# A change to a kernel

A Trainium2 kernel in raw Bass. Each change is traced through the code before it is run; then its result is given, and at the end why.

## The kernel

This version passes the check below. Parts that the changes do not touch are left out, as marked.

~~~python
from contextlib import ExitStack
import concourse.bass as bass
from concourse import mybir
F32 = mybir.dt.float32
F32R = mybir.dt.float32r
ALU = mybir.AluOpType
ACT = mybir.ActivationFunctionType
AX_X = mybir.AxisListType.X
P = 128
EPS = 1e-5
def cross_attention(nc, x, ctx, w_text, b_text, w_audio, b_audio, w_out, b_out,
                    g1, beta1, g2, beta2, g_out, beta_out, out):
    B, L, D = x.shape
    _, S, DA = ctx.shape
    H = w_text.shape[1]
    KD, KA, KH = D // P, DA // P, H // P
    SCALE = float(H) ** -0.5
    assert D == H == 4 * P and DA % P == 0 and S < P
    T = 2
    ROWS = T * P
    STEPS = B * L // ROWS
    PER_BATCH = L // ROWS
    BS = B * S
    KEYS = [(at, min(P, BS - at)) for at in range(0, BS, P)]
    SW = S + 3
    SC = S + 1
    X_AT, X_ROW = 16, D + 32
    B_AT = 512 - P - SW
    QUAD_AT, QUAD_W = B_AT + SW - 1, D + 2
    LIN_B, SCORE_B, NX_B = SW - 1, 0, S
    LIN_A, SCORE_A, NX_A = 0, 1, S + 1
    WIDTH = [SW + D] + [D - k * P + SW for k in range(1, KD)]
    OFFSET = [sum(WIDTH[:k]) for k in range(KD)]
    Y_AT = [OFFSET[0] + SW] + OFFSET[1:]
    COLS = sum(WIDTH)
    FEAT_AT = [OFFSET[0]] + [OFFSET[k] + D - k * P for k in range(1, KD)]
    SCORE_AT = [FEAT_AT[0] + SCORE_B] + [FEAT_AT[k] + SCORE_A for k in range(1, KD)]
    LIN_AT = [FEAT_AT[0] + LIN_B] + [FEAT_AT[k] + LIN_A for k in range(1, KD)]
    NX_AT = [FEAT_AT[0] + NX_B] + [FEAT_AT[k] + NX_A for k in range(1, KD)]
    with ExitStack() as stack:
        def sb(name, shape, dt=F32):
            return stack.enter_context(nc.sbuf_tensor(name, shape, dt))
        def sem(name):
            return stack.enter_context(nc.semaphore(name))
        psT = stack.enter_context(nc.psum_tensor("psT", [P, 512], F32))
        psY = stack.enter_context(nc.psum_tensor("psY", [P, T, 1024], F32))
        psE = stack.enter_context(nc.psum_tensor("psE", [P, 512], F32))
        psO = stack.enter_context(nc.psum_tensor("psO", [P, 512], F32))
        psD = stack.enter_context(nc.psum_tensor("psD", [P, 512], F32))
        B_BANK = (psY[:, 0, 0:512], psY[:, 1, 0:512])
        A_BANK = (psY[:, 0, 512:1024], psY[:, 1, 512:1024])
        ident = sb("ident", [P, P])
        proj_hi = sb("proj_hi", [P, B, COLS], F32R)
        proj_lo = sb("proj_lo", [P, B, COLS], F32R)
        val_hi = sb("val_hi", [P, B, H], F32R)
        val_lo = sb("val_lo", [P, B, H], F32R)
        score_c = sb("score_c", [P, B, SC])
        score_d = psD[:, 0:BS].rearrange("p (b s) -> p b s", b=B)
        floor = psD[:, BS:BS + 2 * T]
        gain = sb("gain", [P, H])
        shift = sb("shift", [P, H])
        neg_half = sb("neg_half", [P, 4])
# ... lines 63 to 67 left out
        sc_part = sb("sc_part", [P, T, SC])
        stat = sb("stat", [P, B, 2 * T])
        stat_eps = sb("stat_eps", [P, B, 2 * T])
        rstd = sb("rstd", [P, B, 2 * T])
        logits = sb("logits", [P, 2, T, S])
        neg_max = sb("neg_max", [P, B, T])
        prob = sb("prob", [P, 2, T, S])
        prob_sum = sb("prob_sum", [P, B, T])
        inv_sum = sb("inv_sum", [P, B, T])
        prob_hi = sb("prob_hi", [S, 2, T * P], F32R)
        prob_lo = sb("prob_lo", [S, 2, T * P], F32R)
        hid = sb("hid", [P, 2, T, H])
        shift2 = sb("shift2", [P, B, T])
        zs = sb("zs", [P, B, T, H])
        waste_dve = sb("waste_dve", [P, 4, H + 32], mybir.dt.bfloat16)
        waste_act = sb("waste_act", [P, 2, H], mybir.dt.bfloat16)
        VECS = (g1, g2, beta2, b_audio, beta1, b_text)
# ... lines 85 to 108 left out
        def borrow(where, n):
            used[where] += n
            assert used[where] <= room[where].shape[1]
            return room[where][:, used[where] - n:used[where]]
        values = borrow(0, B * H)
        vbuf = values[:, 0:len(KEYS) * H].rearrange("p (n h) -> p n h", n=len(KEYS))
# ... lines 115 to 121 left out
        diag = borrow(1, BS)
        assert len(KEYS) <= KA
        vb_hi = wa[:, 0:len(KEYS), :].bitcast(F32R)
        wt = xs_rows[:, 0:2, :, X_AT:X_AT + D].rearrange("p b t d -> p (b t) d")
        wo = xs_rows[:, 2:4, :, X_AT:X_AT + D].rearrange("p b t d -> p (b t) d")
        assert KH * D == B * H
        wtT_hi, wtT_lo = val_hi, val_lo
        wt_loaded = [sem(f"wt_loaded{k}") for k in range(KD)]
        wa_loaded = sem("wa_loaded")
        wo_loaded = [sem(f"wo_loaded{n}") for n in range(2)]
        ctx_loaded, vec_loaded = sem("ctx_loaded"), sem("vec_loaded")
        bt_loaded, bo_loaded = sem("bt_loaded"), sem("bo_loaded")
        gs_loaded, t_copied = sem("gs_loaded"), sem("t_copied")
# ... lines 135 to 148 left out
        wo_hi_ready, wo_ready, val_placed = sem("wo_hi_ready"), sem("wo_ready"), sem("val_placed")
        vsum_ready, vmean_ready = sem("vsum_ready"), sem("vmean_ready")
        val_psum, val_ready, val_hi_ready, val_lo_ready = sem("val_psum"), sem("val_ready"), sem("val_hi_ready"), sem("val_lo_ready")
# ... lines 152 to 154 left out
        W_BANK = (psT[:], B_BANK[0], psD[:], psO[:])
        V_BANK = (A_BANK[0], A_BANK[1], B_BANK[1], psE[:])
        VAL_BANK = (psT[:], B_BANK[0], A_BANK[1])
        KSQ = (kSq0, A_BANK[1][:, 0:BS], B_BANK[1][:, 0:BS], psE[:, 0:BS])
        M_BANK = (B_BANK[0], A_BANK[0], psO[:], A_BANK[1])
        C_BANK, D_BANK = psE[:], psD[:]
# ... lines 161 to 166 left out
        rstd_ready = sem("rstd_ready")
        logits_ready = sem("logits_ready")
        max_ready = sem("max_ready")
        prob_ready = sem("prob_ready")
        inv_ready, probT_psum = sem("inv_ready"), sem("probT_psum")
        prob_hi_ready, prob_lo_ready = sem("prob_hi_ready"), sem("prob_lo_ready")
        mix_psum, hid_ready, sq_ready = sem("mix_psum"), sem("hid_ready"), sem("sq_ready")
        shift2_ready = sem("shift2_ready")
        z_ready, zg_ready, out_ready = sem("z_ready"), sem("zg_ready"), sem("out_ready")
        LAST = STEPS - 1
        GAIN_P, SHIFT_P, MIX_P = psT[:], B_BANK[0], A_BANK[1]
        gain_p_ready, shift_p_ready, early_gain, gained_ready, out_tail = sem("gain_p_ready"), sem("shift_p_ready"), sem("early_gain"), sem("gained_ready"), sem("out_tail")
        SEGMENTS = sum(1 for at, w in KEYS for q in range(B) if max(q * S, at) < min((q + 1) * S, at + w))
        f32 = lambda ap: ap.bitcast(F32)
        def pipeline(eng, body, first):
            for b in range(1, B):
                body(b, 0, lambda lag, b=b: b - lag >= 0)
            for k in range(1, first):
                for b in range(B):
                    body(b, k, lambda lag, s=k * B + b: s - lag >= 0)
            with eng.Fori(first, STEPS // B) as i:
                for b in range(B):
                    body(b, i, lambda lag: True)
            body(0, STEPS // B, lambda lag: lag > 0)
        assert T == 2 and B == 4
        def wait_if_positive(eng, s, per, i, const):
            value = per * B * i + const
            if isinstance(i, int) and value <= 0:
                return
            eng.wait_ge(s, value)
        block = stack.enter_context(nc.Block())
        @block.sync
        def _(sp):
            wt_rows = w_text.rearrange("(k p) h -> p k h", p=P)
            for k in range(2):
                sp.dma_start(wt[:, k, :], wt_rows[:, k, :]).then_inc(wt_loaded[k], 16)
            sp.dma_start(cx, ctx.rearrange("b s d -> s b d")).then_inc(ctx_loaded, 16)
            for k in range(2, KD):
                sp.dma_start(wt[:, k, :], wt_rows[:, k, :]).then_inc(wt_loaded[k], 16)
            sp.dma_start(wa[:], w_audio.rearrange("(k p) h -> p k h", p=P)).then_inc(wa_loaded, 16)
            wo_rows = w_out.rearrange("(k p) h -> p k h", p=P)
            sp.wait_ge(wt_loaded[2], 16)
            for n in range(2):
                sp.dma_start(wo[:, 2 * n:2 * n + 2, :], wo_rows[:, 2 * n:2 * n + 2, :]).then_inc(wo_loaded[n], 16)
            def copy_gram(k):
                at, n = Y_AT[k], D - k * P
                for buf, made in ((proj_hi, g_hi), (proj_lo, g_lo)):
                    sp.wait_ge(made, k + 1)
                    one = f32(buf[:, 0:1, at:at + n])
                    sp.dma_start(f32(buf[:, 1:B, at:at + n]), one.to_broadcast([P, B - 1, n])).then_inc(t_copied, 16)
            def body(b, i, live):
                if live(0):
                    if isinstance(i, int) and i == 0:
                        if b == 0:
                            sp.wait_ge(wtT_psum, KH)
                            sp.wait_ge(lin_ready, 2)
                        if b == 1:
                            copy_gram(0)
                            sp.wait_ge(lin_ready, KD)
                        if b == 2:
                            for k in range(1, KD):
                                copy_gram(k)
                            sp.wait_ge(wo_ready, KH)
                    for t in range(T):
                        wait_if_positive(sp, hid_ready, T, i, T * (b - B) + t + 1)
                        src = x[b, bass.ds(i * ROWS, ROWS), :].rearrange("(p t) d -> p t d", t=T)[:, t, :]
                        sp.dma_start(xs[:, b, t, :], src).then_inc(x_loaded[b][t], 16)
                if isinstance(i, int) and (i, b) == (0, B - 1):
                    sp.wait_ge(m_psum, KD)
                    for n, (at, w) in enumerate(KEYS):
                        for made, src, dst in ((val_hi_ready, f32(vb_hi), val_hi), (val_lo_ready, vbuf, val_lo)):
                            sp.wait_ge(made, n + 1)
                            for q in range(B):
                                lo, hi = max(q * S, at), min((q + 1) * S, at + w)
                                if lo < hi:
                                    sp.dma_start(f32(dst[lo - q * S:hi - q * S, q, :]), src[lo - at:hi - at, n, :]).then_inc(val_placed, 16)
                if live(6):
                    q, j = (b - 6) % B, i + (b - 6) // B
                    wait_if_positive(sp, out_ready, T, i, T * (b - 6) + T)
                    dst = out[q, bass.ds(j * ROWS, ROWS), :].rearrange("(p t) d -> p t d", t=T)
                    sp.dma_start(dst, zs[:, q, :, :]).then_inc(out_stored[q], 16)
            for b in range(B):
                body(b, 0, lambda lag, b=b: b - lag >= 0)
# ... lines 250 to 256 left out
            for q, t, done, count in ((LAST - 2, 0, out_ready, T * (LAST - 2) + 1), (LAST - 1, 0, out_tail, 1),
                                      (LAST - 1, 1, out_tail, 2), (LAST, 0, out_tail, 3),
                                      (LAST - 2, 1, out_ready, T * (LAST - 2) + 2), (LAST, 1, out_tail, 4)):
                sp.wait_ge(done, count)
                dst = out[q % B, bass.ds(q // B * ROWS, ROWS), :].rearrange("(p t) d -> p t d", t=T)[:, t, :]
                sp.dma_start(dst, zs[:, q % B, t, :]).then_inc(out_stored[q % B], 16)
            for b in range(B):
                sp.wait_ge(out_stored[b], 16 * (PER_BATCH + (1 if b >= B - 3 else 0)))
        @block.gpsimd
        def _(pool):
            nc.gpsimd.memset(ident[:], 1.0).then_inc(pool_own, 1)
            nc.gpsimd.memset(mean_of, 1.0 / H).then_inc(ones_ready, 1)
            nc.gpsimd.memset(ones, 1.0).then_inc(ones_ready, 1)
# ... lines 270 to 285 left out
            def keys_lo(k):
                pool.wait_ge(vT_ready, k + 1)
                pool.wait_ge(vT_hi_ready, k + 1)
                nc.gpsimd.tensor_tensor(vT_lo[:, k, :], vT[:, k, :], f32(vT_hi[:, k, :]), ALU.subtract).then_inc(vT_lo_ready, 1)
            def out_lo(k):
                pool.wait_ge(wo_hi_ready, k + 1)
                nc.gpsimd.tensor_tensor(wo_lo[:, k, :], wo[:, k, :], f32(wo_hi[:, k, :]), ALU.subtract).then_inc(wo_ready, 1)
            keys_lo(0)
            out_lo(0)
# ... lines 295 to 315 left out
            def gain_of(b, i, t, lag):
                q = (b - lag) % B
                wait_if_positive(pool, z_ready, T, i, T * (b - lag) + t + 1)
                nc.gpsimd.tensor_tensor(zs[:, q, t, :], zs[:, q, t, :], gain[:], ALU.mult).then_inc(zg_ready, 1)
            def shift_of(b, i, t, lag):
                q = (b - lag) % B
                wait_if_positive(pool, zg_ready, T, i, T * (b - lag) + t + 1)
                nc.gpsimd.tensor_tensor(zs[:, q, t, :], zs[:, q, t, :], shift[:], ALU.add).then_inc(out_ready, 1)
            def body(b, i, live):
                if live(2) or live(4):
                    wait_if_positive(pool, stat_ready, 1, i, b - 1)
                    nc.gpsimd.tensor_tensor(rstd[:, b, :], stat_eps[:, b, :], neg_half[:], ALU.pow).then_inc(rstd_ready, 1)
                if live(4):
                    q = (b - 4) % B
                    wait_if_positive(pool, rstd_ready, 1, i, b - 1)
                    nc.gpsimd.tensor_tensor(shift2[:, q, :], sc[:, q, :, S], rstd[:, b, T:2 * T], ALU.mult).then_inc(shift2_ready, 1)
                if live(5):
                    gain_of(b, i, 1, 5)
                    shift_of(b, i, 1, 5)
                if isinstance(i, int) and i == STEPS // B:
                    pool.wait_ge(early_gain, 1)
                    nc.gpsimd.tensor_tensor(zs[:, b, 0, :], zs[:, b, 0, :], shift[:], ALU.add).then_inc(out_ready, 1)
                elif live(4):
                    gain_of(b, i, 0, 4)
                    shift_of(b, i, 0, 4)
            pipeline(pool, body, 2)
            def root(n, q, at, w):
                pool.wait_ge(stat_ready, n)
                nc.gpsimd.tensor_tensor(rstd[:, q, at:at + w], stat_eps[:, q, at:at + w], neg_half[:, 0:w], ALU.pow).then_inc(rstd_ready, 1)
            def mean_shift(n, j):
                pool.wait_ge(rstd_ready, n)
                nc.gpsimd.tensor_tensor(shift2[:, j % B, :], sc[:, j % B, :, S], rstd[:, j % B, T:2 * T], ALU.mult).then_inc(shift2_ready, 1)
            root(STEPS, (LAST + 2) % B, 0, 2 * T)
            mean_shift(STEPS, LAST - 2)
            def late_gain(j, t):
                pool.wait_ge(z_ready, T * j + t + 1)
                nc.gpsimd.tensor_tensor(zs[:, j % B, t, :], zs[:, j % B, t, :], gain[:], ALU.mult).then_inc(zg_ready, 1)
            def late_shift(j, t):
                pool.wait_ge(zg_ready, T * j + t)
                nc.gpsimd.tensor_tensor(zs[:, j % B, t, :], zs[:, j % B, t, :], shift[:], ALU.add).then_inc(out_ready, 1)
# ... lines 356 to 364 left out
        def _(act):
# ... lines 366 to 369 left out
            def load_row(row, v, loaded):
                act.dma_start(row[:], v.rearrange("(a h) -> a h", a=1).to_broadcast([P, H])).then_inc(loaded, 16)
            def text_sum(n, k):
                act.wait_ge(wt_loaded[k], 16)
                act.wait_ge(act_own, n + 1)
                nc.scalar.activation(waste_act[:, 0, :], wt[:, k, :], ACT.Copy, scale=-1.0 / H,
                                     accum_out=sums[:, k:k + 1]).then_inc(act_own, 1)
            def audio(k):
                act.wait_ge(vT_psum, k + 1)
                for dst, made in ((vT, vT_ready), (vT_hi, vT_hi_ready)):
                    nc.scalar.activation(dst[:, k, :], V_BANK[k][:, 0:BS], ACT.Identity,
                                         bias=vec_cols[:, 3 * KH + k:3 * KH + k + 1]).then_inc(made, 1)
            nc.scalar.activation(mean_r, mean_of, ACT.Copy).then_inc(mean_r_ready, 1)
            def out_hi(n):
                act.wait_ge(wo_loaded[n], 16)
                for k in (2 * n, 2 * n + 1):
                    nc.scalar.activation(wo_hi[:, k, :], wo[:, k, :], ACT.Copy).then_inc(wo_hi_ready, 1)
# ... lines 387 to 405 left out
            def t_hi(k):
                act.wait_ge(g_psum, k + 1)
                for at, n, skip in ((Y_AT[k], P, 0), (Y_AT[k] + P, D - (k + 1) * P, P))[:KD - k]:
                    last = nc.scalar.activation(proj_hi[:, 0, at:at + n], W_BANK[k][:, skip:skip + n], ACT.Copy,
                                                scale=1.0 if skip == 0 else 2.0)
                last.then_inc(g_hi, 1)
# ... lines 412 to 418 left out
            def value_hi(n):
                w = KEYS[n][1]
                act.wait_ge(vmean_ready, n + 1)
                nc.scalar.activation(vb_hi[0:w, n, :], vbuf[0:w, n, :], ACT.Identity, bias=vmean[0:w, 1, n:n + 1]).then_inc(val_hi_ready, 1)
            for k in range(KH):
                act.wait_ge(kn_ready, k + 1)
                nc.scalar.activation(kT[:, k, :], kT[:, k, :], ACT.Identity,
                                     bias=vec_cols[:, 2 * KH + k:2 * KH + k + 1]).then_inc(kT_ready, 1)
                if k >= 1:
                    act.wait_ge(kT_ready, k)
                    nc.scalar.activation(kg_hi[:, k - 1, :], kT[:, k - 1, :], ACT.Copy, scale=g1s[:, k - 1:k]).then_inc(kg_hi_ready, 1)
            act.wait_ge(kT_ready, KH)
            nc.scalar.activation(kg_hi[:, KH - 1, :], kT[:, KH - 1, :], ACT.Copy, scale=g1s[:, KH - 1:KH]).then_inc(kg_hi_ready, 1)
            def hi_part(b, i, t):
                wait_if_positive(act, xT_psum, T, i, T * b + t + 1)
                wait_if_positive(act, proj_psum, T, i, T * (b - 2) + t + 1)
                nc.scalar.activation(x_hi[:, b % 2, t, :], psT[:], ACT.Copy).then_inc(x_hi_ready, 1)
            hi_part(0, 0, 0)
            act.wait_ge(cd_rows_psum, 1)
            nc.scalar.activation(cd_rows[:], C_BANK[0:2, 0:BS], ACT.Copy).then_inc(cd_rows_ready, 1)
            hi_part(0, 0, 1)
            for k in range(KD):
                act.wait_ge(m_psum, k + 1)
                nc.scalar.activation(proj_hi[:, :, SCORE_AT[k]:SCORE_AT[k] + S],
                                     M_BANK[k][:, 0:BS].rearrange("p (b s) -> p b s", b=B), ACT.Copy).then_inc(m_hi, 1)
                if k < len(KEYS):
                    value_hi(k)
            def square(b, i, t):
                q = (b - 3) % B
                wait_if_positive(act, hid_ready, T, i, T * (b - 3) + t + 1)
                wait_if_positive(act, sq_ready, T, i, T * (b - 4) + t + 1)
                nc.scalar.activation(waste_act[:, t, :], hid[:, (b - 3) % 2, t, :], ACT.Square,
                                     bias=sc[:, q, t, S:S + 1],
                                     accum_out=stat[:, (b + 1) % B, T + t:T + t + 1]).then_inc(sq_ready, 1)
            def normalise(b, i, t):
                q = (b - 4) % B
                wait_if_positive(act, shift2_ready, 1, i, b - 3)
                stored = i + (b - 4) // B
                if t == 0 and (not isinstance(stored, int) or stored > 0):
                    act.wait_ge(out_stored[q], 16 * stored)
                nc.scalar.activation(zs[:, q, t, :], hid[:, b % 2, t, :], ACT.Identity,
                                     bias=shift2[:, q, t:t + 1], scale=rstd[:, b, T + t:T + t + 1]).then_inc(z_ready, 1)
            def exponentials(b, i):
                q = (b - 2) % B
                wait_if_positive(act, max_ready, 1, i, b - 1)
                wait_if_positive(act, probT_psum, 1, i, b - 3)
                for t in range(T):
                    nc.scalar.activation(prob[:, b % 2, t, :], logits[:, b % 2, t, :], ACT.Exp,
                                         bias=neg_max[:, q, t:t + 1],
                                         accum_out=prob_sum[:, q, t:t + 1]).then_inc(prob_ready, 1)
            def prob_round(b, i):
                wait_if_positive(act, probT_psum, 1, i, b - 1)
                wait_if_positive(act, mix_psum, T, i, T * (b - 4) + T)
                nc.scalar.activation(prob_hi[:, b % 2, :], psE[0:S, 0:T * P], ACT.Copy).then_inc(prob_hi_ready, 1)
            def body(b, i, live):
                if live(0):
                    hi_part(b, i, 0)
                else:
                    params(GAIN_P, gain, x_lo_ready, T * STEPS, gain_p_ready)
                if live(3):
                    square(b, i, 0)
                if live(4):
                    normalise(b, i, 0)
                if live(2):
                    exponentials(b, i)
                if live(0):
                    hi_part(b, i, 1)
                if live(2):
                    prob_round(b, i)
                if live(3):
                    square(b, i, 1)
                if live(4):
                    normalise(b, i, 1)
            def params(where, row, freed, count, made):
                act.wait_ge(freed, count)
                nc.scalar.activation(where, row[:], ACT.Copy).then_inc(made, 1)
            pipeline(act, body, 1)
            END = STEPS // B
            params(SHIFT_P, shift, quad_ready, T * LAST + 1, shift_p_ready)
            normalise(1, END, 0)
            exponentials(1, END)
            prob_round(1, END)
            square(1, END, 0)
            square(1, END, 1)
            normalise(1, END, 1)
            for t in range(T):
                square(2, END, t)
        @block.vector
        def _(dve):
            own = [0]
            def link(ins):
                own[0] += 1
                ins.then_inc(dve_own, 1)
                dve.wait_ge(dve_own, own[0])
            def centre_text(n):
                k = 2 * n
                dve.wait_ge(wt_loaded[k], 16)
                link(nc.vector.reduce_sum(sums[:, 8 + k:9 + k], wt[:, k, :], axis=AX_X))
                link(nc.vector.tensor_scalar(sums[:, k:k + 1], sums[:, 8 + k:9 + k], -1.0 / H, None, ALU.mult))
                nc.vector.tensor_scalar(wt[:, k, :], wt[:, k, :], sums[:, k:k + 1], None, ALU.add).then_inc(wc_ready, 1)
                dve.wait_ge(act_own, n + 2)
                nc.vector.tensor_scalar(wt[:, k + 1, :], wt[:, k + 1, :], sums[:, k + 1:k + 2], None, ALU.add).then_inc(wc_ready, 1)
            centre_text(0)
            centre_text(1)
            dve.wait_ge(vec_psum, 1)
            nc.vector.tensor_copy(vec_cols[:], psE[:, 0:len(VECS) * KH]).then_inc(vec_ready, 1)
            for k in range(KH):
                dve.wait_ge(wtT_hi_ready, k + 1)
                nc.vector.tensor_tensor(wtT_lo[:, k, :], W_BANK[k], f32(wtT_hi[:, k, :]), ALU.subtract).then_inc(wtT_lo_ready, 1)
            dve.wait_ge(bt_loaded, 16)
            link(nc.vector.reduce_sum(sums[:, 4:5], bt_rows[:], axis=AX_X))
            link(nc.vector.tensor_scalar(sums[:, 5:6], sums[:, 4:5], -1.0 / H, None, ALU.mult))
            nc.vector.tensor_scalar(bt_rows[:], bt_rows[:], sums[:, 5:6], None, ALU.add).then_inc(bc_ready, 1)
            dve.wait_ge(vec_ready, 1)
            nc.vector.scalar_tensor_tensor(cd_cols[:, :, 0], vec_cols[:, 5 * KH:6 * KH], sums[:, 5:6], g1s, ALU.add, ALU.mult).then_inc(cd_cols_ready, 1)
            nc.vector.tensor_scalar(cd_cols[:, :, 1], vec_cols[:, 4 * KH:5 * KH], SCALE, None, ALU.mult).then_inc(cd_cols_ready, 1)
            def linear(k):
                nc.vector.tensor_tensor_reduce(out=waste_dve[:, k, 0:H], in0=wt[:, k, :], in1=bt_rows[:], scale=2.0, scalar=0.0,
                                               op0=ALU.mult, op1=ALU.add, accum_out=lin[:, k:k + 1]).then_inc(lin_ready, 1)
# ... lines 538 to 541 left out
            def t_lo(k):
                dve.wait_ge(g_hi, k + 1)
                for at, n, skip in ((Y_AT[k], P, 0), (Y_AT[k] + P, D - (k + 1) * P, P))[:KD - k]:
                    last = nc.vector.scalar_tensor_tensor(proj_lo[:, 0, at:at + n], W_BANK[k][:, skip:skip + n],
                                                          1.0 if skip == 0 else 2.0, f32(proj_hi[:, 0, at:at + n]),
                                                          ALU.mult, ALU.subtract)
                last.then_inc(g_lo, 1)
            def lo_part(b, i, t):
                wait_if_positive(dve, x_hi_ready, T, i, T * b + t + 1)
                nc.vector.tensor_tensor(x_lo[:, b % 2, t, :], psT[:], f32(x_hi[:, b % 2, t, :]),
                                        ALU.subtract).then_inc(x_lo_ready, 1)
            dve.wait_ge(mean_psum, 1)
            for k in range(KH):
                nc.vector.tensor_tensor(kT[:, k, :], vT[:, k, :], A_BANK[0][:, 0:BS], ALU.subtract).then_inc(kc_ready, 1)
            t_lo(0)
            for k in range(1, KH):
                dve.wait_ge(ksq_ready, k + 1)
                if k > 1:
                    dve.wait_ge(ksqsum_ready, k - 1)
                nc.vector.tensor_tensor(kSqSum, kSq0 if k == 1 else kSqSum, KSQ[k], ALU.add).then_inc(ksqsum_ready, 1)
            link(nc.vector.memset(kvar[:], 1.0))
            t_lo(1)
# ... lines 564 to 580 left out
            def value(n):
                w = KEYS[n][1]
                dve.wait_ge(val_psum, n + 1)
                nc.vector.tensor_tensor_reduce(out=vbuf[0:w, n, :], in0=VAL_BANK[n][0:w, :], in1=bo_rows[0:w, :], scale=1.0, scalar=0.0,
                                               op0=ALU.add, op1=ALU.add, accum_out=vmean[0:w, 0, n:n + 1]).then_inc(val_ready, 1)
                dve.wait_ge(val_ready, n + 1)
                nc.vector.tensor_scalar(vmean[0:w, 1, n:n + 1], vmean[0:w, 0, n:n + 1], -1.0 / H, None, ALU.mult).then_inc(vmean_ready, 1)
            def value_lo(n):
                w = KEYS[n][1]
                dve.wait_ge(val_hi_ready, n + 1)
                nc.vector.scalar_tensor_tensor(vbuf[0:w, n, :].bitcast(F32R), vbuf[0:w, n, :], vmean[0:w, 1, n:n + 1],
                                               f32(vb_hi[0:w, n, :]), ALU.add, ALU.subtract).then_inc(val_lo_ready, 1)
# ... lines 593 to 599 left out
            for k in range(KH):
                dve.wait_ge(kg_hi_ready, k + 1)
                nc.vector.scalar_tensor_tensor(kg_lo[:, k, :], kT[:, k, :], g1s[:, k:k + 1], f32(kg_hi[:, k, :]),
                                               ALU.mult, ALU.subtract).then_inc(kg_lo_ready, 1)
            value(2)
            lo_part(0, 0, 0)
            lo_part(0, 0, 1)
            dve.wait_ge(dve_own, own[0])
            for k in range(KD):
                dve.wait_ge(m_hi, k + 1)
                dst = slice(SCORE_AT[k], SCORE_AT[k] + S)
                nc.vector.tensor_tensor(proj_lo[:, :, dst], M_BANK[k][:, 0:BS].rearrange("p (b s) -> p b s", b=B),
                                        f32(proj_hi[:, :, dst]), ALU.subtract).then_inc(m_lo, 1)
                if k == 0:
                    dve.wait_ge(cd_psum, 1)
                    nc.vector.tensor_copy(score_c[:, :, 0:S], C_BANK[:, 0:BS].rearrange("p (b s) -> p b s", b=B)).then_inc(cd_ready, 1)
                    dve.wait_ge(cd_psum, 2)
                    link(nc.vector.memset(floor, H * EPS))
# ... lines 618 to 620 left out
            def part_of_scores(b, i, t):
                q = (b - 1) % B
                wait_if_positive(dve, projB_psum, T, i, T * (b - 1) + t + 1)
                nc.vector.tensor_tensor(sc_part[:, t, :], psY[:, t, B_AT:B_AT + SC], score_c[:, q, :], ALU.add).then_inc(part_ready, 1)
            def scores_and_quad(b, i, t):
                q = (b - 1) % B
                wait_if_positive(dve, proj_psum, T, i, T * (b - 1) + t + 1)
                wait_if_positive(dve, part_ready, T, i, T * (b - 1) + t + 1)
                at = 512 + D - P + SCORE_A
                nc.vector.tensor_tensor(sc[:, q, t, :], psY[:, t, at:at + SC], sc_part[:, t, :], ALU.add).then_inc(sc_ready, 1)
                nc.vector.tensor_tensor_reduce(out=waste_dve[:, t, 0:QUAD_W], in0=psY[:, t, QUAD_AT:QUAD_AT + QUAD_W],
                                               in1=xs_rows[:, q, t, X_AT - 1:X_AT + D + 1], scale=1.0, scalar=sums[:, 6:7],
                                               op0=ALU.mult, op1=ALU.add,
                                               accum_out=stat[:, (b + 1) % B, t:t + 1]).then_inc(quad_ready, 1)
            def guard(b, i, live):
                if live(2):
                    wait_if_positive(dve, quad_ready, T, i, T * (b - 2) + T)
                wait_if_positive(dve, sq_ready, T, i, T * (b - 4) + T)
                nc.vector.scalar_tensor_tensor(stat_eps[:, b, :], stat[:, b, :], H * EPS, floor, ALU.add, ALU.max).then_inc(stat_ready, 1)
            def residual(b, i, t, mixed=None):
                q = (b - 3) % B
                wait_if_positive(dve, mix_psum, T, i, T * (b - 3) + t + 1)
                wait_if_positive(dve, inv_ready, 1, i, b - 2)
                wait_if_positive(dve, z_ready, T, i, T * (b - 5) + t + 1)
                nc.vector.scalar_tensor_tensor(hid[:, (b - 3) % 2, t, :], psO[:] if mixed is None else mixed, inv_sum[:, q, t:t + 1],
                                               xs[:, q, t, :], ALU.mult, ALU.add).then_inc(hid_ready, 1)
            def shifted_logits(b, i):
                q = (b - 2) % B
                wait_if_positive(dve, rstd_ready, 1, i, b - 1)
                wait_if_positive(dve, sc_ready, T, i, T * (b - 2) + T)
                wait_if_positive(dve, prob_ready, T, i, T * (b - 4) + T)
                for t in range(T):
                    nc.vector.scalar_tensor_tensor(logits[:, b % 2, t, :], sc[:, q, t, 0:S], rstd[:, b, t:t + 1],
                                                   score_d[:, q, :], ALU.mult, ALU.add).then_inc(logits_ready, 1)
                wait_if_positive(dve, logits_ready, T, i, T * (b - 2) + T)
                nc.vector.reduce_max(neg_max[:, q, :], logits[:, b % 2, :, :], axis=AX_X, negate=True).then_inc(max_ready, 1)
            def inverse_sum(b, i):
                q = (b - 2) % B
                wait_if_positive(dve, prob_ready, T, i, T * (b - 2) + T)
                nc.vector.reciprocal(inv_sum[:, q, :], prob_sum[:, q, :]).then_inc(inv_ready, 1)
            def prob_rest(b, i):
                wait_if_positive(dve, prob_hi_ready, 1, i, b - 1)
                nc.vector.tensor_tensor(prob_lo[:, b % 2, :], psE[0:S, 0:T * P], f32(prob_hi[:, b % 2, :]),
                                        ALU.subtract).then_inc(prob_lo_ready, 1)
            def body(b, i, live):
                if live(2) or live(4):
                    guard(b, i, live)
                if live(3):
                    residual(b, i, 0)
                if live(0):
                    lo_part(b, i, 0)
                if live(2):
                    shifted_logits(b, i)
                if live(1):
                    part_of_scores(b, i, 0)
                    scores_and_quad(b, i, 0)
                if live(3):
                    residual(b, i, 1)
                if live(0):
                    lo_part(b, i, 1)
                if live(2):
                    inverse_sum(b, i)
                    if not live(0):
                        dve.wait_ge(gain_p_ready, 1)
                        wait_if_positive(dve, z_ready, T, i, T * (b - 4) + 1)
                        nc.vector.tensor_tensor(zs[:, b, 0, :], zs[:, b, 0, :], GAIN_P, ALU.mult).then_inc(early_gain, 1)
                    prob_rest(b, i)
                if live(1):
                    part_of_scores(b, i, 1)
                    scores_and_quad(b, i, 1)
            def gained(j, t):
                q = j % B
                dve.wait_ge(hid_ready, T * j + t + 1)
                dve.wait_ge(out_stored[q], 16 * (PER_BATCH - 1))
                nc.vector.scalar_tensor_tensor(zs[:, q, t, :], hid[:, j % 2, t, :], sc[:, q, t, S:S + 1], GAIN_P,
                                               ALU.add, ALU.mult).then_inc(gained_ready, 1)
            def scaled(j, t, roots, gains):
                q = j % B
                dve.wait_ge(shift_p_ready, 1)
                dve.wait_ge(rstd_ready, roots)
                dve.wait_ge(gained_ready, gains)
                nc.vector.scalar_tensor_tensor(zs[:, q, t, :], zs[:, q, t, :], rstd[:, q, T + t:T + t + 1], SHIFT_P,
                                               ALU.mult, ALU.add).then_inc(out_tail, 1)
            def late_guard(j, at, w, squares):
                dve.wait_ge(sq_ready, squares)
                nc.vector.scalar_tensor_tensor(stat_eps[:, j % B, at:at + w], stat[:, j % B, at:at + w], H * EPS, floor[:, 0:w],
                                               ALU.add, ALU.max).then_inc(stat_ready, 1)
            pipeline(dve, body, 2)
            END = STEPS // B
# ... lines 710 to 728 left out
        def _(pe):
            def parts3(a_hi, a_lo, b_hi, b_lo):
                return (a_hi, b_hi), (a_hi, b_lo), (a_lo, b_hi)
            def keep_busy(count, bank):
                for n in range(count):
                    nc.tensor.matmul(bank[:, 0:P], ident[:], ident[:], start=True, stop=True)
            def text_transposes(j):
                pe.wait_ge(wc_ready, j + 1)
                for k in range(KH):
                    last = nc.tensor.transpose(W_BANK[k][:, j * P:(j + 1) * P], wt[:, j, k * P:(k + 1) * P], ident[:])
                    if j == KD - 1:
                        last.then_inc(wtT_psum, 1)
            def audio_product(k):
                for j in range(KA):
                    last = nc.tensor.matmul(V_BANK[k][:, 0:BS], wa[:, j, k * P:(k + 1) * P], cxT[:, j, :],
                                            start=(j == 0), stop=(j == KA - 1))
                last.then_inc(vT_psum, 1)
# ... lines 746 to 768 left out
            def gram(k):
                passes = [(h, a, w) for h in range(KH) for a, w in parts3(wtT_hi, wtT_lo, wtT_hi, wtT_lo)]
                for n, (h, a, w) in enumerate(passes):
                    last = nc.tensor.matmul(W_BANK[k][:, 0:D - k * P], a[:, h, k * P:(k + 1) * P], w[:, h, k * P:D],
                                            start=(n == 0), stop=(n == len(passes) - 1))
                last.then_inc(g_psum, 1)
# ... lines 775 to 790 left out
            def values_product(n):
                at, keys = KEYS[n]
                passes = [(h, a, w) for h in range(KH) for a, w in parts3(vT_hi, vT_lo, wo_hi, wo_lo)]
                for m, (h, a, w) in enumerate(passes):
                    last = nc.tensor.matmul(VAL_BANK[n][0:keys, :], a[:, h, at:at + keys], w[:, h, :],
                                            start=(m == 0), stop=(m == len(passes) - 1))
                last.then_inc(val_psum, 1)
            def key_scales():
                pe.wait_ge(diag_ready, 1)
                for at, w in KEYS:
                    last = nc.tensor.matmul(A_BANK[0][:, at:at + w], ones[0:w, :], diag[0:w, at:at + w], start=True, stop=True)
                last.then_inc(krows_psum, 1)
# ... lines 803 to 810 left out
            def transpose_x(b, i, t):
                pe.wait_ge(x_loaded[b][t], 16 * (i + 1))
                wait_if_positive(pe, x_lo_ready, T, i, T * b + t)
                for k in range(KD):
                    last = nc.tensor.transpose(psT[:, k * P:(k + 1) * P], xs[:, b, t, k * P:(k + 1) * P], ident[:])
                last.then_inc(xT_psum, 1)
# ... lines 817 to 824 left out
            def score_weights(k):
                passes = [(h, a, w) for h in range(KH) for a, w in parts3(wtT_hi, wtT_lo, kg_hi, kg_lo)]
                for n, (h, a, w) in enumerate(passes):
                    if k == 0 and n % 3 == 0:
                        pe.wait_ge(kg_lo_ready, h + 1)
                    last = nc.tensor.matmul(M_BANK[k][:, 0:BS], a[:, h, k * P:(k + 1) * P], w[:, h, :],
                                            start=(n == 0), stop=(n == len(passes) - 1))
                last.then_inc(m_psum, 1)
# ... lines 833 to 836 left out
            pe.wait_ge(cd_rows_ready, 1)
            nc.tensor.matmul(C_BANK[:, 0:BS], pick[:, 0, :], cd_rows[:], start=True, stop=True).then_inc(cd_psum, 1)
            nc.tensor.matmul(D_BANK[:, 0:BS], pick[:, 1, :], cd_rows[:], start=True, stop=True).then_inc(cd_psum, 1)
            pe.wait_ge(val_ready, len(KEYS))
            for k in range(1, KD):
                score_weights(k)
            pe.wait_ge(lin_lo_ready, KD)
            PASSES = [(a, w, k) for k in (1, 0, 2, 3) for a, w in parts3(x_hi, x_lo, proj_hi, proj_lo)]
            def transpose_prob(b, i):
                wait_if_positive(pe, prob_ready, T, i, T * (b - 2) + T)
                wait_if_positive(pe, prob_lo_ready, 1, i, b - 2)
                for t in range(T):
                    last = nc.tensor.transpose(psE[0:S, t * P:(t + 1) * P], prob[:, b % 2, t, :], ident[:])
                last.then_inc(probT_psum, 1)
            def project(b, i, t, between=None):
                q, par = (b - 1) % B, (b - 1) % 2
                if isinstance(i, int) and (i, b, t) == (0, 2, 0):
                    pe.wait_ge(t_copied, 2 * 16 * KD)
                wait_if_positive(pe, x_lo_ready, T, i, T * (b - 1) + t + 1)
                wait_if_positive(pe, quad_ready, T, i, T * (b - 2) + t + 1)
                first = isinstance(i, int) and (i, b, t) == (0, 1, 0)
                if first:
                    pe.wait_ge(m_lo, 1)
                for n, (part, w) in enumerate(parts3(x_hi, x_lo, proj_hi, proj_lo)):
                    last = nc.tensor.matmul(psY[:, t, B_AT:512], part[:, par, t, 0:P], w[:, q, 0:SW + P],
                                            start=(n == 0), stop=(n == 2))
                last.then_inc(projB_psum, 1)
                for n, (part, w, k) in enumerate(PASSES):
                    if first and n % 3 == 0:
                        pe.wait_ge(m_lo, k + 1)
                    if n == 3 and between is not None:
                        between(b, i)
                    at, n0 = (SW + P, D - P) if k == 0 else (OFFSET[k], WIDTH[k])
                    to = 512 + max(k - 1, 0) * P
                    last = nc.tensor.matmul(psY[:, t, to:to + n0], part[:, par, t, k * P:(k + 1) * P],
                                            w[:, q, at:at + n0], start=(n == 0), stop=(n == len(PASSES) - 1))
                last.then_inc(proj_psum, 1)
            def mix(b, i, t, lag, mixed=None):
                q = (b - lag) % B
                wait_if_positive(pe, prob_lo_ready, 1, i, b - lag + 1)
                if isinstance(i, int) and (i, b, t) == (0, 2, 0):
                    pe.wait_ge(val_placed, 2 * 16 * SEGMENTS)
                if mixed is None:
                    wait_if_positive(pe, hid_ready, T, i, T * (b - lag) + t)
                for n, (pr, v) in enumerate(((prob_hi, val_hi), (prob_hi, val_lo), (prob_lo, val_hi))):
                    last = nc.tensor.matmul(psO[:] if mixed is None else mixed, pr[:, (b - lag) % 2, t * P:(t + 1) * P], v[0:S, q, :],
                                            start=(n == 0), stop=(n == 2))
                last.then_inc(mix_psum, 1)
            def body(b, i, live):
                if live(0):
                    transpose_x(b, i, 0)
                if live(1):
                    project(b, i, 0)
                if live(3):
                    mix(b, i, 1, 3)
                if live(0):
                    transpose_x(b, i, 1)
                if live(1):
                    project(b, i, 1, transpose_prob if live(2) else None)
                if live(2):
                    mix(b, i, 0, 2)
            pipeline(pe, body, 1)
            END = STEPS // B
# ... lines 900 to 906 left out
_PRE = "L0_xattn_"
_INS = ["x", "ctx_768"] + [_PRE + n for n in ("W_text", "b_text", "W_audio", "b_audio", "W_out", "b_out",
                                              "g1", "beta1", "g2", "beta2", "g_out", "beta_out")]
def kernel(**inputs):
# ... lines 911 to 916 left out
    for name in _INS:
        a = _np.ascontiguousarray(inputs[name])
        arrays[f"in_{name}_dram"] = a
        args.append(nc.dram_tensor(f"in_{name}_dram", a.shape, _mybir.dt.from_np(a.dtype), kind="ExternalInput").ap())
    shape = inputs["x"].shape
    args.append(nc.dram_tensor("out_dram", shape, _mybir.dt.float32, kind="ExternalOutput").ap())
# ... lines 923 to 926 left out
~~~

## The check

Each version is built for the chip and then run in the instruction-level simulator with its race detector on. The run must end, and the outputs must be finite and agree with the reference within bounds. A version can fail by a data race, a semaphore race, a deadlock, NaN or inf, wrong values, a read of memory that it has not written, or a refusal by the build. The simulator fills memory that was never written with NaN and refuses most reads of bytes that still belong to an earlier tile. The race detector takes semaphore waits and drains, with what follows from them, as order. Queue order serves between TensorE's matmuls and transposes, except in the row-tile case below; on another engine it does not order a compute instruction's write after an earlier compute instruction's read, whatever the distance. It also counts as data races, when nothing orders them, two engines on one PSUM bank and 32-partition quadrant, reads included; two matmuls from different row tiles of one tiling mode into one bank and quadrant; and two Pool instructions in which different Q7 cores both read or both write the same 16 partitions, the cores being counted from each operand's start partition. A wait on an engine's compute instruction covers its earlier compute instructions. Most reads of SBUF or PSUM bytes last written under another tensor's name are refused, padding included.

## Change 1, to the kernel above

~~~diff
--- before.py
+++ after.py
@@ -52,8 +52,8 @@
         ident = sb("ident", [P, P])
         proj_hi = sb("proj_hi", [P, B, COLS], F32R)
         proj_lo = sb("proj_lo", [P, B, COLS], F32R)
-        val_hi = sb("val_hi", [P, B, H], F32R)
-        val_lo = sb("val_lo", [P, B, H], F32R)
+        val_a = sb("val_a", [P, B, H], F32R)
+        val_b = sb("val_b", [P, B, H], F32R)
         score_c = sb("score_c", [P, B, SC])
         score_d = psD[:, 0:BS].rearrange("p (b s) -> p b s", b=B)
         floor = psD[:, BS:BS + 2 * T]
@@ -71,11 +71,13 @@
         rstd = sb("rstd", [P, B, 2 * T])
         logits = sb("logits", [P, 2, T, S])
         neg_max = sb("neg_max", [P, B, T])
-        prob = sb("prob", [P, 2, T, S])
+        S_A = P - S
+        S_B = S - S_A
+        prob = psD[:, BS + 2 * T:BS + 2 * T + T * S].rearrange("p (t s) -> p t s", t=T)
+        parts = sb("parts", [P, T, 2 * S], F32R)
         prob_sum = sb("prob_sum", [P, B, T])
         inv_sum = sb("inv_sum", [P, B, T])
-        prob_hi = sb("prob_hi", [S, 2, T * P], F32R)
-        prob_lo = sb("prob_lo", [S, 2, T * P], F32R)
+        parts_t = sb("parts_t", [P, 2, T, 2, P], F32R)
         hid = sb("hid", [P, 2, T, H])
         shift2 = sb("shift2", [P, B, T])
         zs = sb("zs", [P, B, T, H])
@@ -125,7 +127,7 @@
         wt = xs_rows[:, 0:2, :, X_AT:X_AT + D].rearrange("p b t d -> p (b t) d")
         wo = xs_rows[:, 2:4, :, X_AT:X_AT + D].rearrange("p b t d -> p (b t) d")
         assert KH * D == B * H
-        wtT_hi, wtT_lo = val_hi, val_lo
+        wtT_hi, wtT_lo = val_a, val_b
         wt_loaded = [sem(f"wt_loaded{k}") for k in range(KD)]
         wa_loaded = sem("wa_loaded")
         wo_loaded = [sem(f"wo_loaded{n}") for n in range(2)]
@@ -170,13 +172,22 @@
         prob_ready = sem("prob_ready")
         inv_ready, probT_psum = sem("inv_ready"), sem("probT_psum")
         prob_hi_ready, prob_lo_ready = sem("prob_hi_ready"), sem("prob_lo_ready")
+        parts_t_ready = sem("parts_t_ready")
         mix_psum, hid_ready, sq_ready = sem("mix_psum"), sem("hid_ready"), sem("sq_ready")
         shift2_ready = sem("shift2_ready")
         z_ready, zg_ready, out_ready = sem("z_ready"), sem("zg_ready"), sem("out_ready")
         LAST = STEPS - 1
         GAIN_P, SHIFT_P, MIX_P = psT[:], B_BANK[0], A_BANK[1]
         gain_p_ready, shift_p_ready, early_gain, gained_ready, out_tail = sem("gain_p_ready"), sem("shift_p_ready"), sem("early_gain"), sem("gained_ready"), sem("out_tail")
-        SEGMENTS = sum(1 for at, w in KEYS for q in range(B) if max(q * S, at) < min((q + 1) * S, at + w))
+        PLACES = ((True, val_a, 0, 0, S), (True, val_a, S, 0, S_A), (True, val_b, 0, S_A, S), (False, val_b, S_B, 0, S))
+        def segments(n):
+            at, w = KEYS[n]
+            for high, dst, row, first, last in PLACES:
+                for q in range(B):
+                    lo, hi = max(q * S + first, at), min(q * S + last, at + w)
+                    if lo < hi:
+                        yield high, dst, q, row + lo - q * S - first, lo - at, hi - lo
+        SEGMENTS = sum(1 for n in range(len(KEYS)) for _ in segments(n))
         f32 = lambda ap: ap.bitcast(F32)
         def pipeline(eng, body, first):
             for b in range(1, B):
@@ -233,13 +244,12 @@
                         sp.dma_start(xs[:, b, t, :], src).then_inc(x_loaded[b][t], 16)
                 if isinstance(i, int) and (i, b) == (0, B - 1):
                     sp.wait_ge(m_psum, KD)
-                    for n, (at, w) in enumerate(KEYS):
-                        for made, src, dst in ((val_hi_ready, f32(vb_hi), val_hi), (val_lo_ready, vbuf, val_lo)):
-                            sp.wait_ge(made, n + 1)
-                            for q in range(B):
-                                lo, hi = max(q * S, at), min((q + 1) * S, at + w)
-                                if lo < hi:
-                                    sp.dma_start(f32(dst[lo - q * S:hi - q * S, q, :]), src[lo - at:hi - at, n, :]).then_inc(val_placed, 16)
+                    for n in range(len(KEYS)):
+                        sp.wait_ge(val_hi_ready, n + 1)
+                        sp.wait_ge(val_lo_ready, n + 1)
+                        for high, dst, q, row, at, w in segments(n):
+                            src = f32(vb_hi) if high else vbuf
+                            sp.dma_start(f32(dst[row:row + w, q, :]), src[at:at + w, n, :]).then_inc(val_placed, 16)
                 if live(6):
                     q, j = (b - 6) % B, i + (b - 6) // B
                     wait_if_positive(sp, out_ready, T, i, T * (b - 6) + T)
@@ -461,15 +471,19 @@
             def exponentials(b, i):
                 q = (b - 2) % B
                 wait_if_positive(act, max_ready, 1, i, b - 1)
-                wait_if_positive(act, probT_psum, 1, i, b - 3)
+                wait_if_positive(act, prob_lo_ready, 1, i, b - 2)
                 for t in range(T):
-                    nc.scalar.activation(prob[:, b % 2, t, :], logits[:, b % 2, t, :], ACT.Exp,
+                    nc.scalar.activation(prob[:, t, :], logits[:, b % 2, t, :], ACT.Exp,
                                          bias=neg_max[:, q, t:t + 1],
                                          accum_out=prob_sum[:, q, t:t + 1]).then_inc(prob_ready, 1)
             def prob_round(b, i):
+                wait_if_positive(act, prob_ready, T, i, T * (b - 2) + T)
+                wait_if_positive(act, probT_psum, 1, i, b - 2)
+                nc.scalar.activation(parts[:, :, S_B:S_B + S], prob, ACT.Copy).then_inc(prob_hi_ready, 1)
+            def parts_out(b, i):
                 wait_if_positive(act, probT_psum, 1, i, b - 1)
                 wait_if_positive(act, mix_psum, T, i, T * (b - 4) + T)
-                nc.scalar.activation(prob_hi[:, b % 2, :], psE[0:S, 0:T * P], ACT.Copy).then_inc(prob_hi_ready, 1)
+                nc.scalar.activation(parts_t[:, b % 2, :, :, :].rearrange("p t h r -> p (t h r)"), psE[:], ACT.Copy).then_inc(parts_t_ready, 1)
             def body(b, i, live):
                 if live(0):
                     hi_part(b, i, 0)
@@ -481,10 +495,11 @@
                     normalise(b, i, 0)
                 if live(2):
                     exponentials(b, i)
+                    prob_round(b, i)
                 if live(0):
                     hi_part(b, i, 1)
                 if live(2):
-                    prob_round(b, i)
+                    parts_out(b, i)
                 if live(3):
                     square(b, i, 1)
                 if live(4):
@@ -498,6 +513,7 @@
             normalise(1, END, 0)
             exponentials(1, END)
             prob_round(1, END)
+            parts_out(1, END)
             square(1, END, 0)
             square(1, END, 1)
             normalise(1, END, 1)
@@ -660,7 +676,8 @@
                 nc.vector.reciprocal(inv_sum[:, q, :], prob_sum[:, q, :]).then_inc(inv_ready, 1)
             def prob_rest(b, i):
                 wait_if_positive(dve, prob_hi_ready, 1, i, b - 1)
-                nc.vector.tensor_tensor(prob_lo[:, b % 2, :], psE[0:S, 0:T * P], f32(prob_hi[:, b % 2, :]),
+                nc.vector.tensor_tensor(parts[:, :, S_B + S:2 * S], prob[:, :, 0:S_A], f32(parts[:, :, S_B:S_B + S_A]), ALU.subtract)
+                nc.vector.tensor_tensor(parts[:, :, 0:S_B], prob[:, :, S_A:S], f32(parts[:, :, S_B + S_A:S_B + S]),
                                         ALU.subtract).then_inc(prob_lo_ready, 1)
             def body(b, i, live):
                 if live(2) or live(4):
@@ -674,6 +691,8 @@
                 if live(1):
                     part_of_scores(b, i, 0)
                     scores_and_quad(b, i, 0)
+                if live(2):
+                    prob_rest(b, i)
                 if live(3):
                     residual(b, i, 1)
                 if live(0):
@@ -684,7 +703,6 @@
                         dve.wait_ge(gain_p_ready, 1)
                         wait_if_positive(dve, z_ready, T, i, T * (b - 4) + 1)
                         nc.vector.tensor_tensor(zs[:, b, 0, :], zs[:, b, 0, :], GAIN_P, ALU.mult).then_inc(early_gain, 1)
-                    prob_rest(b, i)
                 if live(1):
                     part_of_scores(b, i, 1)
                     scores_and_quad(b, i, 1)
@@ -843,10 +861,11 @@
             pe.wait_ge(lin_lo_ready, KD)
             PASSES = [(a, w, k) for k in (1, 0, 2, 3) for a, w in parts3(x_hi, x_lo, proj_hi, proj_lo)]
             def transpose_prob(b, i):
-                wait_if_positive(pe, prob_ready, T, i, T * (b - 2) + T)
-                wait_if_positive(pe, prob_lo_ready, 1, i, b - 2)
+                wait_if_positive(pe, prob_lo_ready, 1, i, b - 1)
+                wait_if_positive(pe, parts_t_ready, 1, i, b - 2)
                 for t in range(T):
-                    last = nc.tensor.transpose(psE[0:S, t * P:(t + 1) * P], prob[:, b % 2, t, :], ident[:])
+                    nc.tensor.transpose(psE[:, 2 * t * P:(2 * t + 1) * P], f32(parts[:, t, S_B:2 * S]), ident[:])
+                    last = nc.tensor.transpose(psE[:, (2 * t + 1) * P:(2 * t + 2) * P], f32(parts[:, t, 0:P]), ident[:])
                 last.then_inc(probT_psum, 1)
             def project(b, i, t, between=None):
                 q, par = (b - 1) % B, (b - 1) % 2
@@ -873,14 +892,14 @@
                 last.then_inc(proj_psum, 1)
             def mix(b, i, t, lag, mixed=None):
                 q = (b - lag) % B
-                wait_if_positive(pe, prob_lo_ready, 1, i, b - lag + 1)
+                wait_if_positive(pe, parts_t_ready, 1, i, b - lag + 1)
                 if isinstance(i, int) and (i, b, t) == (0, 2, 0):
                     pe.wait_ge(val_placed, 2 * 16 * SEGMENTS)
                 if mixed is None:
                     wait_if_positive(pe, hid_ready, T, i, T * (b - lag) + t)
-                for n, (pr, v) in enumerate(((prob_hi, val_hi), (prob_hi, val_lo), (prob_lo, val_hi))):
-                    last = nc.tensor.matmul(psO[:] if mixed is None else mixed, pr[:, (b - lag) % 2, t * P:(t + 1) * P], v[0:S, q, :],
-                                            start=(n == 0), stop=(n == 2))
+                for n, (v, rows) in enumerate(((val_a, P), (val_b, S + S_B))):
+                    last = nc.tensor.matmul(psO[:] if mixed is None else mixed, parts_t[0:rows, (b - lag) % 2, t, n, :], v[0:rows, q, :],
+                                            start=(n == 0), stop=(n == 1))
                 last.then_inc(mix_psum, 1)
             def body(b, i, live):
                 if live(0):
~~~

### Trace

1. The hunks in order.
   - `val_hi`/`val_lo` become `val_a`/`val_b`, same shape.
   - `prob` moves from SBUF to `psD`, columns from `BS + 2 * T`, with no parity. `parts` [P, T, 2S] and `parts_t` [P, 2, T, 2, P] replace `prob_hi`/`prob_lo`.
   - The `wtT_hi, wtT_lo` aliases are renamed, and the semaphore `parts_t_ready` is added.
   - `PLACES`, `segments(n)` and a new `SEGMENTS` are added.
   - The sync engine's placement DMAs iterate `segments(n)`.
   - ACT: `exponentials`, `prob_round` and the new `parts_out`, called in the body and the tail.
   - DVE: `prob_rest` has two subtractions and is called earlier.
   - PE: `transpose_prob` makes four 128-column transposes into `psE`; `mix` makes two matmuls.

2. Shapes. S is not printed as a number. `VAL_BANK` has three entries and `value(2)` is called, which points to len(KEYS) = 3, so BS is 257 to 384 and S is 65 to 96. S = 77 serves as an example: S_A = 51, S_B = 26, BS = 308. `prob` ends at column 308 + 4 + 154 = 466 of 512. This fits for S up to 84; a larger S would fail the slice, but the page does not fix S.

3. Does the split algebra hold? `parts` columns 0:26 hold lo of keys 51..76, columns 26:103 hold hi of keys 0..76, and columns 103:154 hold lo of keys 0..50. The first transpose takes `parts[:, t, S_B:2 * S]`, 128 wide: hi 0..76, then lo 0..50. `val_a` has value-hi in rows 0..76 and value-hi of keys 0..50 in rows 77..127. They match. The second takes `parts[:, t, 0:P]`: lo 51..76, hi 0..76, then 25 unused rows. `val_b` has value-hi of keys 51..76 in rows 0..25 and value-lo in rows 26..102; `rows` = S + S_B = 103. They match too. Together these are hi·hi + lo·hi + hi·lo, the old three products.

4. Is every byte written before it is read? `prob_round` writes columns 26:103, and `prob_rest` writes 103:154 and 0:26, before `prob_lo_ready`, for which `transpose_prob` waits (`b - 1`, so 1 at b = 2, i = 0). `parts_out` reads all 512 columns of `psE`; the four transposes cover 0:128, 128:256, 256:384 and 384:512. `val_a` rows 0:128 and `val_b` rows 0:103 are all targets of the DMAs. No unwritten read.

5. Operands. `prob_rest` has one PSUM input (`prob`) and one SBUF input, which respects the PSUM page's limit of one PSUM tensor input on VectorE. The exponentials write fp32 into PSUM, a 4-byte dtype. `psE[:]` as a transpose output is fp32, within one bank. All legal.

6. Does `psD` now see ACT and DVE at once? DVE touches it in `guard` (`floor`), `shifted_logits` (`score_d`) and `prob_rest`. At b = 2, i = 0, `exponentials` waits `max_ready >= 1`, incremented after `shifted_logits`, and that wait covers the earlier `guard`. ACT then writes and, in `prob_round`, reads; `prob_rest` waits `prob_hi_ready >= 1`. Between `reduce_max` and `prob_rest` DVE issues `part_of_scores` and `scores_and_quad`, which read `psY` and not `psD`. The next `guard` follows `prob_rest` in the queue, hence after ACT's reads, and the next `exponentials` waits the next `max_ready`. In the printed steady state the two engines alternate. The tail's late guards are among left-out lines.

7. Is `parts`, a single buffer, rewritten too soon? At (b = 3, i = 0) `prob_round` waits `probT_psum >= 1`, so the first transposes have read it. `exponentials` waits `prob_lo_ready >= 1` before overwriting `prob`. DVE's write at that step waits `prob_hi_ready >= 2`, which follows the PE wait. `parts_t` has two parities: `parts_out` waits `mix_psum` at T(b - 4) + T, so the reader two steps back is done. `psE` is rewritten only after `parts_t_ready >= b - 2`. All ordered.

8. Could the engines block each other through the new order? In (b = 2, i = 0) PE runs `project(…, 1, transpose_prob)`, which needs `prob_lo_ready >= 1`. That needs DVE to reach `prob_rest`, which comes after `scores_and_quad(b, i, 0)`; that needs only `proj_psum` of t = 0, already issued by PE. ACT gets to `prob_round` after `hi_part(b, i, 0)`. ACT then runs `hi_part(b, i, 1)`, which needs `transpose_x(b, i, 1)`, issued on PE before `project(…, 1)`. No cycle here.

9. The placement counter. The old `SEGMENTS` counted (key block, batch) overlaps once, and the old sync loop issued two DMAs per overlap (hi and lo), so the old total was 2 · 16 · SEGMENTS, equal to the wait. Now `SEGMENTS = sum(1 for n in range(len(KEYS)) for _ in segments(n))`, and `segments(n)` already loops over all four `PLACES`, high and low alike. The DMA loop `for high, dst, q, row, at, w in segments(n):` issues exactly one DMA per item, each `.then_inc(val_placed, 16)`. Does the block run twice? It sits under `(i, b) == (0, B - 1)` with an int i, reached once from `for b in range(B): body(b, 0, …)`.

   The total is therefore 16 · SEGMENTS. In numbers for S = 77, KEYS = (0,128), (128,128), (256,52):
   - place 1 (keys 0..76 per batch) splits at 128 in batch 1 and at 256 in batch 3, so 6 items;
   - place 4 likewise, 6;
   - place 2 (first 51 keys; batch 1 covers 77..127, batch 3 covers 231..281) splits only at 256, 5;
   - place 3 (last 26 keys; batch 1 128..153, batch 3 282..307) does not split, 4.

   SEGMENTS = 21 and the semaphore ends at 336.

10. Who waits? In `mix`, at `(i, b, t) == (0, 2, 0)`, the unchanged line `pe.wait_ge(val_placed, 2 * 16 * SEGMENTS)` now asks for 32 · 21 = 672. This call is reached: `pipeline(pe, body, 1)` runs body(2, 0), where `live(2)` is true and `mix(b, i, 0, 2)` is called. No printed line other than the placement DMA increments `val_placed`. Whatever S is, the wait is twice the supply. PE stops there; `mix_psum` stays at 0, DVE's `residual(3, 0, 0)` waits `mix_psum >= 1`, and the rest stall in turn.

11. Can anything fail before that point? On PE only the prologue and steps b = 1, 2 precede it. `psE` was last used as `C_BANK`: DVE's copy into `score_c` precedes the `prob_lo_ready` awaited by `transpose_prob`. ACT reads C_BANK into `cd_rows` before the increment `cd_rows_ready`, for which PE waits. `psD` as `W_BANK[2]` and `D_BANK` is finished before `floor` is set, since DVE waits `cd_psum >= 2`. The DMAs into `val_a`/`val_b`, which alias the text weights, wait `m_psum >= KD`. SBUF is neutral for S = 77: `parts` and the old `prob` are both 2·2·77·4 = 1232 bytes per partition, and `parts_t` and the old `prob_hi` + `prob_lo` are both 4096.

12. Weighing. The split arithmetic, bank alternation and buffer reuse hold as printed. The wait on `val_placed` asks for twice the increments the DMAs can give, on every schedule, with no earlier fault found. The forecast is a hang of the tensor engine at the first `mix`. The remaining doubt is an overrun of `psD` at a large S, which the build would meet first.

Verdict before the run: it deadlocks (chance of passing: 2 in 100).

### Result

The version deadlocked.

~~~text
DeadlockException: Deadlock detected!
simulate(): machine quiescent with 21 timeline(s) still parked — deadlock:
  core 0 I-1034: parked on SemWait { wait: SyncWait { sync_type: semaphore, id: 201, ant_name: Some("mix_psum"), wait_mode: sem_ge_imm, wait_value: Some(1), wait_reg: None }, receive_overhead_ns: 11 }
  core 0 I-118: parked on SemWait { wait: SyncWait { sync_type: semaphore, id: 202, ant_name: Some("hid_ready"), wait_mode: sem_ge_imm, wait_value: Some(1), wait_reg: None }, receive_overhead_ns: 0 }
  core 0 I-1888: parked on SemWait { wait: SyncWait { sync_type: semaphore, id: 153, ant_name: Some("val_placed"), wait_mode: sem_ge_imm, wait_value: Some(672), wait_reg: None }, receive_overhead_ns: 29 }
  core 0 I-336: parked on SemWait { wait: SyncWait { sync_type: semaphore, id: 191, ant_name: Some("stat_ready"), wait_mode: sem_ge_imm, wait_value: Some(3), wait_reg: None }, receive_overhead_ns: 35 }
[cut]
~~~

## Trying a fix

Steps 9 and 10 found this fault: I-1888 is parked on `val_placed` at 672, which is 32 · 21, while I-1034 on `mix_psum` at 1 and I-118 on `hid_ready` at 1 follow from it. The repair must ask for the supply, `16 * SEGMENTS`. The message is cut.

~~~diff
--- before.py
+++ after.py
@@ -895,5 +895,5 @@
                 wait_if_positive(pe, parts_t_ready, 1, i, b - lag + 1)
                 if isinstance(i, int) and (i, b, t) == (0, 2, 0):
-                    pe.wait_ge(val_placed, 2 * 16 * SEGMENTS)
+                    pe.wait_ge(val_placed, 16 * SEGMENTS)
                 if mixed is None:
                     wait_if_positive(pe, hid_ready, T, i, T * (b - lag) + t)
~~~

`segments(n)` yields one item per DMA and each DMA adds 16, so the new wait equals the whole supply, 336, and still covers every placed row. The loop's buffer waits on `parts`, `parts_t`, `psE` and `psD` look ordered. The risk lies in what the hang hid: the left-out tail of the vector engine may read `floor` in `psD` beside the scalar engine's exponentials. That seems the smaller likelihood. Chance of passing: 86 in 100.

The patched version passed the check.

The pass shows that the wait can now be met; that it equals the supply follows from `segments(n)` and the printed DMA loop. The patch cures the fault: every placement DMA is still awaited, no order beyond that is added, and nothing of the change is given up. The forecast's fear about `floor` in the tail was a guess at left-out lines; the race detector reported nothing there. No other printed line waits on `val_placed`. The patched version was not run on a chip.

## Why change 1 failed

A wait for more than all the increments that will ever be issued never ends. The rule comes from the code's arithmetic and the message. Before the change `SEGMENTS` counted overlaps, with two DMAs for each, so the factor 2 made wait and supply equal. The Trainium skill's page on debugging hangs names unsatisfiable semaphore waits as a cause of hangs, so a chip would hang too (not run).

The trace in hindsight. The forecast was right; steps 9 and 10 decided it.

Step 8 is false in "that needs only `proj_psum` of t = 0": `scores_and_quad` also waits for `part_ready`, 3 at b = 2. The same engine's preceding `part_of_scores` supplies it, so no cycle arises.

S = 77 in step 2 was an example that the message's count agrees with. The doubt over the width of `psD` is settled: the build went through, so 6S + 4 fits in 512. The pass of the patched version supports steps 3 to 7 in the simulator. The tail in step 6 and other incrementers in step 10 rested on left-out lines; the patched version passed with those lines as they are.

To carry over. When a change redefines what a count such as `SEGMENTS` counts, recompute every wait that uses it against the increments now issued, including waits the diff leaves untouched.
